# A change to a kernel

A Trainium2 kernel in raw Bass. Each change is traced through the code before it is run; then its result is given, and at the end why.

## The inputs

From the reference program:

~~~python
kernel_name = 'mk_conv_attn_hybrid_d4_conv_nchw512_r4_ca5826'
~~~

The reference program's inputs, by name, type and shape:

~~~text
x: float32 [4, 128, 16, 32]
L0_conv_w_qkv: float32 [128, 384]
L0_conv_b_qkv: float32 [384]
L0_conv_w_out: float32 [128, 128]
L0_conv_b_out: float32 [128]
L0_conv_gamma1: float32 [128]
L0_conv_beta1: float32 [128]
L0_conv_gamma2: float32 [128]
L0_conv_beta2: float32 [128]
L1_conv_Wq: float32 [192, 128]
L1_conv_Wk: float32 [192, 128]
L1_conv_Wv: float32 [128, 128]
L1_conv_Wout: float32 [128, 128]
L1_conv_bout: float32 [128]
L2_attn_in_proj_weight: float32 [384, 128]
L2_attn_in_proj_bias: float32 [384]
L2_attn_out_weight: float32 [128, 128]
L2_attn_out_bias: float32 [128]
L2_ffn_W1: float32 [512, 128]
L2_ffn_b1: float32 [512]
L2_ffn_W2: float32 [512, 512]
L2_ffn_b2: float32 [512]
L2_ffn_W3: float32 [128, 512]
L2_ffn_b3: float32 [128]
L3_attn_Wq: float32 [128, 128]
L3_attn_Wk: float32 [128, 128]
L3_attn_Wv: float32 [128, 128]
L3_attn_Wff1: float32 [128, 128]
L3_attn_bff1: float32 [128]
L3_attn_Wff2: float32 [128, 128]
L3_attn_bff2: float32 [128]
L3_ffn_gate_w: float32 [8, 128]
L3_ffn_base_w1: float32 [8, 256, 128]
L3_ffn_spline_w1: float32 [8, 256, 128, 8]
L3_ffn_scaler_w1: float32 [8, 256, 128]
L3_ffn_base_w2: float32 [8, 256, 128]
L3_ffn_spline_w2: float32 [8, 256, 128, 8]
L3_ffn_scaler_w2: float32 [8, 256, 128]
L3_ffn_base_w3: float32 [8, 128, 256]
L3_ffn_spline_w3: float32 [8, 128, 256, 8]
L3_ffn_scaler_w3: float32 [8, 128, 256]
~~~

## The kernel

This version passes the check below. Parts that the changes do not touch are left out, as marked.

~~~python
from contextlib import ExitStack
import numpy as np
import concourse.bass as bass
from concourse import mybir
F32 = mybir.dt.float32
BF16 = mybir.dt.bfloat16
F16 = mybir.dt.float16
ALU = mybir.AluOpType
ACT = mybir.ActivationFunctionType
AX = mybir.AxisListType
B = 4
C = 128
# ... lines 13 to 20 left out
NE = 8
FF = 256
NB = 8
NF = NB + 1
# ... lines 25 to 37 left out
class Signals:
    def __init__(self, nc, stage):
        self.nc, self.stage, self.sem, self.per, self.n = nc, stage, {}, {}, {}
# ... lines 41 to 44 left out
    def up(self, ins, name, by=1):
        ins.then_inc(self.sem[name], by)
        self.n[name] += by
    def seq(self, eng, ins, name, i=None):
        self.up(ins, name)
        self.wait(eng, name, self.n[name], i)
    def wait(self, eng, name, n, i=None):
        if i is None:
            if n > 0:
                eng.wait_ge(self.sem[name], n)
        elif self.per[name]:
            eng.wait_ge(self.sem[name], i * self.per[name] + n)
# ... lines 57 to 59 left out
def layer_norm_pe(pe, sg, ones, src, sq, mean_ps, var_ps, k, i, src_sig, src_n):
    sg.wait(pe, src_sig, src_n, i)
    sg.up(pe.matmul(mean_ps, ones, src, start=True, stop=True), "ln_mean")
    sg.wait(pe, "ln_sq", k, i)
    sg.up(pe.matmul(var_ps, ones, sq, start=True, stop=True), "ln_var")
# ... lines 65 to 68 left out
    sg.up(act.activation(sd, var_ps, ACT.Sqrt, bias=eps), "ln_sd")
def layer_norm_dve(dve, sg, src, xc, sd, mean_ps, dst, k, i, gamma=None, beta=None):
    sg.wait(dve, "ln_mean", k, i)
    sg.seq(dve, dve.tensor_tensor(xc, src, mean_ps, ALU.subtract), "ln_cent", i)
    sg.wait(dve, "ln_sd", k, i)
    sg.seq(dve, dve.reciprocal(sd, sd), "dve_step", i)
    if gamma is None:
        sg.seq(dve, dve.tensor_tensor(dst, xc, sd, ALU.mult), "ln_out", i)
    else:
        sg.seq(dve, dve.tensor_tensor(xc, xc, sd, ALU.mult), "dve_step", i)
        sg.seq(dve, dve.tensor_scalar(dst, xc, gamma, beta, ALU.mult, ALU.add), "ln_out", i)
def inverse_root_act(act, sg, sd, var_ps, eps, var_sig, n, done):
    sg.wait(act, var_sig, n)
    sg.up(act.activation(sd, var_ps, ACT.Sqrt, bias=eps), done)
def global_attention(nc, t):
    UNITS, TASKS = HEADS * QT, 2 * B
    GROUPS = 4
    with ExitStack() as ctx:
# ... lines 87 to 90 left out
        sg = Signals(nc, "global")
        sg.add(ga_loads=0, ga_loads_sp=0, x_load=0, preset=0, zeros=0, zero_rows=0, ew_load=0, ew_scaled=0, ew_store=0,
# ... lines 93 to 104 left out
        rr, oT, on = sb("rr", [P, S]), sb("oT", [P, S]), sb("on", [P, S])
# ... lines 106 to 113 left out
        raw = ExpertWeights(sb, 0)
# ... lines 115 to 118 left out
        a = t.dram
# ... lines 120 to 139 left out
        def _(sp):
            for b in range(B):
                sg.up(sp.dma_start(xb[b][:], x_dram[b]), "x_load", 16)
            for dst, src in loads[0::2]:
                sg.up(sp.dma_start(dst, src), "ga_loads_sp", 16)
        @block.gpsimd
        def _(pool):
            for dst, src in loads[1::2]:
                sg.up(pool.dma_start(dst, src), "ga_loads", 16)
# ... lines 149 to 155 left out
            raw.load(pool, a, NE - 1, sg, "ew_load")
# ... lines 157 to 161 left out
            raw.store(pool, t, NE - 1, sg, "ew_store")
            sg.wait(pool, "ew_store", 16 * ExpertWeights.STORES)
# ... lines 164 to 319 left out
        def _(act):
# ... lines 321 to 330 left out
            def projected(n, name, dst, p):
                l, k = layer(n), 0 if name == "qm" else 2
                if name == "qm":
# ... lines 334 to 337 left out
                    sg.up(act.activation(dst[n % 2][p][:], pM[:], ACT.Identity, scale=scaled(p), **more), "qm")
                else:
# ... lines 340 to 342 left out
                    sg.up(act.activation(dst[n % 3][p][:], pM[:], ACT.Identity, scale=mask(p), bias=bias0[:, 2 + p:3 + p] if l == 0 else mark(p)), "khat")
# ... lines 344 to 388 left out
        def _(dve):
# ... lines 390 to 468 left out
                    sg.up(dve.tensor_scalar(on[:], xc[0][:], cols[:, 5:6], cols[:, 6:7], ALU.mult, ALU.add), "on")
# ... lines 470 to 488 left out
            for n in range(TASKS + 2):
                for u in range(UNITS):
# ... lines 491 to 500 left out
                    if n == TASKS and u >= 22:
                        if u == 22:
                            sg.wait(dve, "ew_load", 16 * ExpertWeights.LOADS)
                        for k in range(3 * (u - 22), min(3 * (u - 22) + 3, ExpertWeights.PARTS)):
                            ins = raw.scale(dve, k)
# ... lines 506 to 514 left out
def batch_attention(nc, t):
    with ExitStack() as ctx:
# ... lines 517 to 520 left out
        sg = Signals(nc, "batch")
        sg.add(ba_loads=0, zs_done=1, qkv_ps=B, qkv_done=B, ba_step=4 * B + 6, ba_shift=1, ba_exp=1, attn_done=B, ot_ps=1,
               ot_done=1, proj_ps=1, x3_done=1)
# ... lines 524 to 533 left out
        a = t.dram
# ... lines 535 to 538 left out
        def _(sp):
            for dst, src in loads:
                sg.up(sp.dma_start(dst, src), "ba_loads", 16)
# ... lines 542 to 583 left out
                    ins = dve.tensor_tensor(sc[:, b], sc[:, b], mx[:, b:b + 1, :].to_broadcast([P, B, HEADS]), ALU.subtract)
                    if b < B - 1:
                        sg.seq(dve, ins, "ba_step", i)
                sg.seq(dve, ins, "ba_shift", i)
                sg.wait(dve, "ba_exp", 1, i)
                sg.seq(dve, dve.tensor_reduce(rs[:], bykey, AX.X, ALU.add), "ba_step", i)
                sg.seq(dve, dve.reciprocal(rs[:], rs[:]), "ba_step", i)
                for b in range(B):
                    sg.seq(dve, dve.tensor_tensor(prod[:].rearrange("p (k h d) -> p k h d", k=B, h=HEADS),
                                                  values.rearrange("p k (h d) -> p k h d", d=DH),
                                                  sc[:, b].rearrange("p k (h o) -> p k h o", o=1).to_broadcast([P, B, HEADS, DH]),
                                                  ALU.mult), "ba_step", i)
                    sg.seq(dve, dve.tensor_reduce(o[:, b, :], prod[:].rearrange("p (k c) -> p c k", k=B), AX.X, ALU.add), "ba_step", i)
                    ob = o[:, b, :].rearrange("p (h d) -> p h d", d=DH)
                    sg.seq(dve, dve.tensor_tensor(ob, ob, rs[:, b, :].rearrange("p (h o) -> p h o", o=1).to_broadcast([P, HEADS, DH]),
                                                  ALU.mult), "attn_done", i)
                sg.wait(dve, "proj_ps", 1, i)
                sg.seq(dve, dve.scalar_tensor_tensor(out=tile(t.x3), in0=pp[:].rearrange("p (b n) -> p b n", b=B), scalar=bo[:, 0:1],
                                                     in1=tile(t.x2), op0=ALU.add, op1=ALU.add), "x3_done", i)
        for name in sg.per:
            if sg.per[name]:
                sg.check(name)
def flow(nc, t):
    NV = KH * B
    GROUPS = [(0, 1), (2, 3)]
    G = len(GROUPS)
    LIFT = 4096.0
    BLOCKS = [("h", 1, 1), ("h", 1, 2), ("h", 0, 2), ("h", 0, 1), ("h", 1, 0), ("l", 0, 3), ("h", 0, 0), ("l", 1, 0), ("l", 1, 1),
              ("l", 1, 2), ("l", 0, 0), ("h", 2, 0), ("h", 3, 1), ("l", 0, 1), ("h", 3, 0), ("h", 2, 1), ("l", 2, 0), ("l", 2, 1),
              ("l", 3, 0), ("l", 3, 1), ("l", 1, 3), ("l", 0, 2), ("l", 3, 2), ("h", 3, 2), ("h", 3, 3), ("l", 2, 3), ("l", 2, 2),
              ("h", 2, 2), ("l", 3, 3), ("h", 0, 3), ("h", 2, 3), ("h", 1, 3)]
    with ExitStack() as ctx:
        def sb(name, shape, dt=F32):
            return ctx.enter_context(nc.sbuf_tensor(name, shape, dt))
        sg = Signals(nc, "flow")
        sg.add(fl_loads=0, y_mm=0, y_step=0, y_act=0, w13_ps=0, w13_done=0, v_ps=0, prep=0, part=0, rest=0,
               ones_set=0, wm_ps=0, zeros=0, cleared=0, scales=0, large_set=0, k_ps=0, slope=0, states=0)
        sg.add(ew_load=0, ew_scaled=1, ew_store=0)
        step = dict(u1=4 * G, h1=8 * G, lo1=4 * G, u2=4 * G, h2=8 * G, lo2=4 * G, copied=4, seed1=4, seed2=4, base=6, hsum=3, hist=1)
        sg.add(**{name: UN * k for name, k in step.items()})
        sg.add(ready=0, turned=0)
        def wait(eng, name, n, w):
            sg.wait(eng, name, w * step[name] + n)
        def turn(eng):
            eng.wait_ge(sg.sem["ready"], 2)
            eng.drain()
        w1, w3n, w2f, w13f, w3 = sb("w1", [P, HID]), sb("w3n", [P, HID]), sb("w2f", [P, KH, HID]), sb("w13f", [P, KH, HID]), sb("w3", [P, KH, C])
        W2, W13 = sb("W2", [P, NP, KH, HID], F16), sb("W13", [P, NP, KH, HID], F16)
        W2D, W13D = sb("W2D", [P, KH, HID], F16), sb("W13D", [P, KH, HID], F16)
        b1, b2, b3 = sb("b1", [P, KH]), sb("b2", [P, KH]), sb("b3", [P, 1])
        yc, ysq, ysd, y0, b3dt = sb("yc", [P, B]), sb("ysq", [P, B]), sb("ysd", [P, B]), sb("y0", [P, B]), sb("b3dt", [P, 1])
        wb3, hb = sb("wb3", [P, KH]), sb("hb", [P, NV])
        r, y1, b2s, zero = sb("r", [P, 4, NV]), sb("y1", [P, NV]), sb("b2s", [P, NV]), sb("zero", [P, B], F16)
        third, minus, twice, base = sb("third", [P, NV]), sb("minus", [P, NV]), sb("twice", [P, NV]), sb("base", [P, NV])
        wmax, wpow, winv, wdiag = sb("wmax", [P, 2]), sb("wpow", [2, 1]), sb("winv", [2, 1]), sb("wdiag", [2, 4])
        wscale, wup, unscale2, coefs = sb("wscale", [P, 2]), sb("wup", [P, 2]), sb("unscale2", [P, 1]), sb("coefs", [P, 3])
        wtop, large = sb("wtop", [P, 1]), sb("large", [P, 1], mybir.dt.int32)
        COEFS = [c * WLOW / WMAX for c in (DT / 2, DT, DT / 6)]
        H1, H2 = sb("H1", [P, NV, 3], F16), sb("H2", [P, NV, 3], F16)
        h1, h2 = sb("h1", [P, NV, 3]), sb("h2", [P, 4, NV, 3])
        L1, L2 = sb("L1", [P, NV, 3], F16), sb("L2", [P, NV, 3], F16)
        inner, outer, both = sb("inner", [P, NV]), sb("outer", [P, NV]), sb("both", [P, NV])
        hist = sb("hist_h", [P, KH, S, B])
        slope, Y, ones1 = sb("slope_d", [P, S, B]), sb("Y", [P, B, S]), sb("ones1", [P, S])
        raw = ExpertWeights(sb, "f")
        p1, p2 = (ctx.enter_context(nc.psum_tensor(n, [P, KH, S], F32)) for n in ("p1", "p2"))
        pw = [p1[:, n, :] for n in range(2)]
        py, pv = p2[:, 0, :], p2[:, 1, :]
        cols = lambda x, q: x[:, B * q[0]:B * q[-1] + B]
        mb = lambda x: x.rearrange("p (m b) -> p m b", b=B)
        flat = lambda x: x.rearrange("p n s -> p (n s)")
        sums = lambda x: x[:, :, 0:B]
        splits = [(w2f[:], lambda q: W2[:, q]), (w13f[:], lambda q: W13[:, q])]
        a = t.dram
        col = lambda ap: ap.rearrange("(p o) -> p o", o=1)
        loads = [(w1[:], a["ff_w1"]), (w3n[:], a["L2_ffn_W3"]), (w2f[:], a["ff_w2"]), (w3[:], a["ff_w3"]), (b1[:], a["ff_b1"]),
                 (b3[:], col(a["L2_ffn_b3"]))] + [(b2[:, m:m + 1], col(a["L2_ffn_b2"][P * m:P * m + P])) for m in range(KH)]
        block = ctx.enter_context(nc.Block())
        @block.sync
        def _(sp):
# ... lines 664 to 673 stand in the diff
            sg.up(pool.memset(minus[:], -4.0 / 3.0), "ones_set")
            sg.up(pool.memset(hist[:, :, STEPS:S, :], 0.0), "ones_set")
            sg.up(pool.memset(zero[:], 0.0), "zeros")
            for x in (H1, H2):
                sg.up(pool.memset(x[:, :, 1], LIFT), "zeros")
                sg.up(pool.memset(x[:, :, 2], 0.0), "zeros")
            sg.up(pool.memset(h1[:, :, 1], 0.0), "zeros")
            sg.up(pool.memset(h1[:, :, 2], -1.0), "zeros")
            for e in range(4):
                sg.up(pool.memset(h2[:, e, :, 1], 0.0), "zeros")
                sg.up(pool.memset(h2[:, e, :, 2], -1.0), "zeros")
            sg.wait(pool, "ones_set", 3)
            with pool.Fori(0, STEPS // UN) as i:
                turn(pool)
                for w in range(UN):
                    wait(pool, "copied", 1, w)
                    sg.seq(pool, pool.tensor_tensor(third[:], r[:, 3, :], minus[:], ALU.mult), "base")
                    sg.seq(pool, pool.tensor_tensor(third[:], third[:], r[:, 3, :], ALU.add), "base")
                    sg.seq(pool, pool.tensor_tensor(third[:], third[:], hb[:], ALU.add), "base")
                    wait(pool, "copied", 3, w)
                    sg.seq(pool, pool.tensor_tensor(twice[:], r[:, 1, :], r[:, 1, :], ALU.add), "base")
                    sg.seq(pool, pool.tensor_tensor(twice[:], twice[:], r[:, 0, :], ALU.add), "base")
                    sg.up(pool.tensor_tensor(base[:], twice[:], third[:], ALU.add), "base")
                    wait(pool, "h2", 6 * G, w)
                    sg.seq(pool, pool.tensor_tensor(inner[:], h2[:, 1, :, 0], h2[:, 2, :, 0], ALU.add), "hsum")
                    wait(pool, "h2", 8 * G, w)
                    sg.seq(pool, pool.tensor_tensor(outer[:], h2[:, 0, :, 0], h2[:, 3, :, 0], ALU.add), "hsum")
                    sg.seq(pool, pool.tensor_tensor(both[:], inner[:], outer[:], ALU.add), "hsum")
                    sg.up(pool.tensor_tensor(hist[:, :, bass.ds(UN * i + w, 1), :].rearrange("p m o b -> p m (o b)"), mb(both[:]),
                                             mb(inner[:]), ALU.add), "hist")
                    if w == 0:
                        pool.sem_clear(sg.sem["ready"])
                for name in step:
                    pool.wait_ge(sg.sem[name], UN * step[name])
                pool.drain()
                for name in step:
                    pool.sem_clear(sg.sem[name])
                pool.drain().then_inc(sg.sem["ready"], 2)
                pool.drain().then_inc(sg.sem["turned"], 1)
        def product(pe, w, e, out, W, WD, H, L, high, low, done):
            left, owed, high_in, low_in = [2 * KH] * KH, list(GROUPS), 0, 0
            for part, k, m in BLOCKS:
                group = next(n for n, q in enumerate(GROUPS) if k in q) + 1
                if part == "h" and group > high_in:
                    wait(pe, high, 2 * (G * e + group) - 1, w)
                    high_in = group
                if part == "l" and group > low_in:
                    wait(pe, low, G * e + group, w)
                    low_in = group
                left[m] -= 1
                columns = slice(B * k, B * k + B)
                terms = [(W[:, q, k, P * m:P * m + P], H[:, columns, 0]) for q in range(NP)] if part == "h" else [
                    (WD[:, k, P * m:P * m + P], L[:, columns, 1])]
                for n, (weights, x) in enumerate(terms):
                    ins = pe.matmul(out[:, m, 0:B], weights, x, start=False, stop=(left[m] == 0 and n == len(terms) - 1), skip_group_check=True)
                if owed and all(left[c] == 0 for c in owed[0]):
                    sg.up(ins, done)
                    owed.pop(0)
            assert not owed
        @block.tensor
        def _(pe):
            sg.wait(pe, "fl_loads", 16 * len(loads))
            sg.up(pe.matmul(py[:, 0:B], t.ones[:], t.x3[:, :, 0], start=True, stop=True), "y_mm")
            sg.wait(pe, "y_act", 1)
            sg.up(pe.matmul(py[:, 0:B], t.ones[:], ysq[:], start=True, stop=True), "y_mm")
            for k in range(KH):
                if k >= 2:
                    sg.wait(pe, "w13_done", k - 1)
                sg.up(pe.matmul(pw[k % 2], w3n[:, P * k:P * k + P], w1[:], start=True, stop=True), "w13_ps")
            sg.wait(pe, "y_step", 3)
            for m in range(KH):
                pe.matmul(pv[:, B * m:B * m + B], w1[:, P * m:P * m + P], y0[:], start=True, stop=True)
            for m in range(KH):
                ins = pe.matmul(pv[:, NV + m:NV + m + 1], w1[:, P * m:P * m + P], b3[:], start=True, stop=True)
            sg.up(ins, "v_ps")
            sg.wait(pe, "scales", 2)
            sg.up(pe.transpose(py[0:2, :P], wmax[:], t.ident[:]), "wm_ps")
            sg.wait(pe, "scales", 8)
            sg.up(pe.matmul(py[:, 0:4], t.ones[0:2, :], wdiag[:], start=True, stop=True), "wm_ps")
            sg.wait(pe, "rest", 2)
# ... lines 754 to 775 left out
        def _(act):
# ... lines 777 to 791 left out
            for n, (wd, whole) in enumerate(((W2D, W2), (W13D, W13))):
                sg.wait(act, "part", n + 1)
                sg.up(act.activation(wd[:], whole[:, 0], ACT.Copy, scale=1.0 / LIFT), "part")
# ... lines 795 to 801 left out
                            for n, q in enumerate(GROUPS):
                                wait(act, "u1", G * (e - 1) + n + 1, w)
                                for x in (H1, h1):
                                    sg.up(act.activation(mb(cols(x[:, :, 0], q)), sums(p1[:, q[0]:q[-1] + 1]), ACT.Tanh, scale=factor[c]), "h1")
                            if e == 0:
                                wait(act, "hsum", 0, w)
                            wait(act, "seed1", e + 1, w)
                            for n, q in enumerate(GROUPS):
                                wait(act, "u2", G * e + n + 1, w)
                                for x in (H2[:, :, 0], h2[:, e, :, 0]):
                                    sg.up(act.activation(mb(cols(x, q)), sums(p2[:, q[0]:q[-1] + 1]), ACT.Tanh, scale=scale), "h2")
            sg.wait(act, "large_set", 1)
            is_large = act.value_load(large[0:1, 0:1], min_val=0, max_val=1)
            counted = dict(sg.n)
            with act.If(is_large == 0):
                steps(WLOW / WMAX, COEFS)
            sg.n.update(counted)
            with act.Else():
                steps(unscale2[:, 0:1], [coefs[:, n:n + 1] for n in range(3)])
        @block.vector
        def _(dve):
            sg.wait(dve, "y_mm", 1)
            sg.seq(dve, dve.tensor_tensor(yc[:], t.x3[:, :, 0], py[:, 0:B], ALU.subtract), "y_step")
            sg.wait(dve, "y_act", 2)
            sg.seq(dve, dve.reciprocal(ysd[:], ysd[:]), "y_step")
            sg.seq(dve, dve.tensor_tensor(y0[:], yc[:], ysd[:], ALU.mult), "y_step")
            sg.wait(dve, "v_ps", 1)
            wide = lambda x: x.rearrange("p (m o) -> p m o", o=1).to_broadcast([P, KH, B])
            sg.seq(dve, dve.tensor_copy(wb3[:], pv[:, NV:NV + KH]), "prep")
            sg.seq(dve, dve.tensor_scalar(b3dt[:], b3[:], DT, None, ALU.mult), "prep")
            sg.seq(dve, dve.tensor_tensor(mb(y1[:]), mb(pv[:, 0:NV]), wide(b1[:]), ALU.add), "prep")
            sg.seq(dve, dve.tensor_reduce(wmax[:, 0:1], w2f[:].rearrange("p k n -> p (k n)"), AX.X, ALU.max, apply_absolute_value=True), "scales")
            sg.wait(dve, "w13_done", KH)
            sg.seq(dve, dve.tensor_reduce(wmax[:, 1:2], w13f[:].rearrange("p k n -> p (k n)"), AX.X, ALU.max, apply_absolute_value=True), "scales")
            sg.wait(dve, "wm_ps", 1)
            sg.seq(dve, dve.tensor_reduce(wpow[:], py[0:2, 0:P], AX.X, ALU.max), "scales")
            sg.seq(dve, dve.tensor_scalar(wpow[:], wpow[:], WLOW, None, ALU.max), "scales")
            bits = lambda x: x.bitcast(mybir.dt.int32)
            sg.seq(dve, dve.tensor_scalar(bits(wpow[:]), bits(wpow[:]), 255 << 23, None, ALU.bitwise_and), "scales")
            sg.seq(dve, dve.tensor_scalar(bits(winv[:]), bits(wpow[:]), -1, 254 << 23, ALU.mult, ALU.add), "scales")
            for n, x in enumerate((wpow, winv)):
                sg.seq(dve, dve.tensor_scalar(wdiag[:, 2 * n:2 * n + 2], t.ident[0:2, 0:2], x[:, 0:1], None, ALU.mult), "scales")
            sg.wait(dve, "wm_ps", 2)
            sg.seq(dve, dve.tensor_reduce(wtop[:], py[:, 0:2], AX.X, ALU.max), "prep")
            sg.seq(dve, dve.tensor_scalar(large[:], wtop[:], WLOW / C, None, ALU.is_gt), "large_set")
            sg.seq(dve, dve.tensor_scalar(wscale[:], py[:, 2:4], C * WMAX, None, ALU.mult), "scales")
            sg.seq(dve, dve.tensor_scalar(wup[:], py[:, 2:4], C * WMAX, None, ALU.mult), "scales")
            sg.seq(dve, dve.tensor_scalar(unscale2[:], py[:, 0:1], C / WMAX, None, ALU.mult), "scales")
            for n, c in enumerate((DT / 2, DT, DT / 6)):
                sg.seq(dve, dve.tensor_scalar(coefs[:, n:n + 1], py[:, 1:2], C / WMAX * c, None, ALU.mult), "scales")
            sg.seq(dve, dve.tensor_scalar(mb(hb[:]), wide(wb3[:]), wup[:, 1:2], None, ALU.mult), "prep")
            sg.seq(dve, dve.tensor_scalar(mb(b2s[:]), wide(b2[:]), wup[:, 0:1], None, ALU.mult), "prep")
            for x, n in ((w2f[:], 0), (w13f[:], 1)):
                sg.seq(dve, dve.tensor_scalar(x, x, wscale[:, n:n + 1], None, ALU.mult), "scales")
            for q in range(NP - 1):
                for n, (full, split) in enumerate(splits):
                    sg.wait(dve, "part", 2 * q + n + 1)
                    sg.seq(dve, dve.tensor_tensor(full, full, split(q), ALU.subtract), "rest")
            sg.wait(dve, "part", 2 * NP)
            sg.wait(dve, "cleared", 2)
            dve.tensor_scalar(sums(p1), mb(y1[:]), wup[:, 1:2], 6.0 / DT, ALU.mult, ALU.mult).then_inc(sg.sem["ready"], 1)
            dve.tensor_copy(sums(p2), mb(b2s[:])).then_inc(sg.sem["ready"], 1)
            sg.wait(dve, "zeros", 5 + 2 + 8)
            def low(H, h, L, layer, e, n, w):
                wait(dve, f"h{layer}", 2 * (G * e + n + 1), w)
                sg.up(dve.tensor_tensor_scan(flat(cols(L, GROUPS[n])), flat(cols(H, GROUPS[n])), flat(cols(h, GROUPS[n])), -1.0, ALU.mult, ALU.add), f"lo{layer}")
            with dve.Fori(0, STEPS // UN) as i:
                turn(dve)
                for w in range(UN):
                    for e in range(4):
                        for n in range(G):
                            low(H1, h1, L1, 1, e, n, w)
                        before = r[:, (e + 3) % 4, :]
                        sg.up(dve.tensor_copy(mb(before), sums(p1)), "copied")
                        wait(dve, "copied", e + 1, w)
                        if e < 3:
                            seed = dve.scalar_tensor_tensor(out=sums(p1), in0=mb(r[:, 3, :]), scalar=(1.0 / 3.0, 1.0 / 3.0, 1.0 / 6.0)[e], in1=mb(hb[:]), op0=ALU.mult, op1=ALU.add)
                        else:
                            wait(dve, "base", 6, w)
                            seed = dve.scalar_tensor_tensor(out=sums(p1), in0=mb(r[:, 2, :]), scalar=2.0, in1=mb(base[:]), op0=ALU.mult, op1=ALU.add)
# ... lines 882 to 888 stand in the diff
                        for n in range(G):
                            low(H2, h2[:, e], L2, 2, e, n, w)
                        sg.up(dve.tensor_copy(sums(p2), mb(b2s[:])), "seed2")
            BLK = S // 4
            for j in range(4):
                sg.wait(dve, "k_ps", j + 1)
                sg.seq(dve, dve.tensor_scalar(slope[:, BLK * j:BLK * j + BLK, :].rearrange("p s b -> p (s b)"), pw[j % 2],
                                              DT / 6, b3dt[:, 0:1], ALU.mult, ALU.add), "slope")
            sg.seq(dve, dve.tensor_copy(Y[:, :, 0], y0[:]), "states")
            for b in range(B):
                sg.seq(dve, dve.tensor_tensor_scan(Y[:, b, 1:S], ones1[:, 0:STEPS], slope[:, 0:STEPS, b], y0[:, b:b + 1],
                                                   ALU.mult, ALU.add), "states")
            sg.seq(dve, dve.tensor_tensor(t.x4[:], t.x3[:], Y[:], ALU.add), "states")
        for name in sg.per:
            if sg.per[name]:
# ... lines 904 to 909 stand in the diff
    def load(self, eng, dram, e, sg, loaded):
        first, second = self.first, self.second
        whole = lambda n: dram[n][e]
        halves = lambda n: whole(n).rearrange("p (k x) -> p k x", k=2)
        for w in range(2):
            sg.up(eng.dma_start(first[:, w, 0:NB, :].rearrange("p c o -> p (c o)"), whole(f"spline{w + 1}")), loaded, 16)
            sg.up(eng.dma_start(first[:, w, NB, :], whole(f"base{w + 1}")), loaded, 16)
            sg.up(eng.dma_start(self.s12[:, w, :], whole(f"scaler{w + 1}")), loaded, 16)
# ... lines 918 to 923 stand in the diff
            x = first[:, n % 2, n // 2, :]
            return dve.tensor_tensor(x, x, self.s12[:, n % 2, :], ALU.mult)
        if n < 3 * NB:
            x = second[:, :, n - 2 * NB, :]
            return dve.tensor_tensor(x, x, self.s3[:], ALU.mult)
        x = (first if n == 3 * NB else second)[:, :, NB, :]
        return dve.tensor_scalar(x, x, 0.5, None, ALU.mult)
    def scale_half(self, dve, n, k):
        first, second = self.first, self.second
        if n < 2 * NB:
            x = first[:, n % 2, n // 2, C * k:C * k + C]
            return dve.tensor_tensor(x, x, self.s12[:, n % 2, C * k:C * k + C], ALU.mult)
        if n < 3 * NB:
            x = second[:, k, n - 2 * NB, :]
            return dve.tensor_tensor(x, x, self.s3[:, k, :], ALU.mult)
        x = (first if n == 3 * NB else second)[:, k, NB, :]
        return dve.tensor_scalar(x, x, 0.5, None, ALU.mult)
    def store(self, eng, t, e, sg, stored):
        whole = lambda x: x[e]
        sg.up(eng.dma_start(whole(t.w12_scaled), self.first[:].rearrange("p w c o -> p (w c o)")), stored, 16)
        sg.up(eng.dma_start(whole(t.w3_scaled), self.second[:].rearrange("p k c o -> p (k c o)")), stored, 16)
def window_attention(nc, t):
    with ExitStack() as ctx:
        def sb(name, shape, dt=F32):
            return ctx.enter_context(nc.sbuf_tensor(name, shape, dt))
        def ps(name):
            return ctx.enter_context(nc.psum_tensor(name, [P, S], F32))
        R = DIL
        sg = Signals(nc, "window")
        sg.add(wa_loads=0, vzero=0, xb_done=1, dve_step=3, ln_mean=2, ln_var=2, ln_sq=2, ln_sd=2, ln_cent=2, ln_out=2,
               wq_ps=1, wk_ps=1, wv_ps=1, wq_done=1, wk_done=1, wv_done=1, wqm=HEADS, wscore=HEADS, wmask=HEADS, wmax=2 * HEADS,
               wprob=HEADS, wpadw=HEADS, wsum=3 * HEADS, wnorm=HEADS, wtrans=HEADS, wcopy=HEADS, wpv=HEADS, wo_done=1,
               f_ps=1, f_done=1, g_ps=1, g_done=1, x5_done=1, logit_ps=1, wa_end=3)
        xb, z, xc, sq, sd = (sb("w" + n, [P, S]) for n in ("xb", "z", "xc", "sq", "sd"))
        qT, kT, xa, f, g, x5, z5 = (sb("w" + n, [P, S]) for n in ("qT", "kT", "xa", "f", "g", "x5", "z5"))
        qm = [sb(f"wqm{n}", [P, S]) for n in range(2)]
        V = sb("wV", [P, R, HEADS * VW])
        sc = [sb(f"wsc{n}", [P, R, P]) for n in range(2)]
        PT = [sb(f"wPT{n}", [P, R, P]) for n in range(2)]
        m, padw, rs = ([sb(f"w{name}{n}", [P, R]) for n in range(2)] for name in ("m", "padw", "rs"))
        w = {n: sb("wa_" + n, [P, C]) for n in ("q", "k", "v", "f1", "f2")}
        bias, gate, band, pads = sb("wa_bias", [P, 2]), sb("wa_gate", [P, NE]), sb("wa_band", [P, P]), sb("wa_pads", [P, 2])
        pS, pT, pM = [ps("wpS0"), ps("wpS1")], [ps("wpT0"), ps("wpT1")], [ps(f"wpM{n}") for n in range(3)]
        pO = ps("wpO")
        a = t.dram
        col = lambda ap: ap.rearrange("(p o) -> p o", o=1)
        loads = [(w["q"][:], a["L3_attn_Wq"]), (w["k"][:], a["L3_attn_Wk"]), (w["v"][:], a["L3_attn_Wv"]), (w["f1"][:], a["L3_attn_Wff1"]),
                 (w["f2"][:], a["L3_attn_Wff2"]), (bias[:, 0:1], col(a["L3_attn_bff1"])), (bias[:, 1:2], col(a["L3_attn_bff2"])),
                 (gate[:], a["gate_t"]), (band[:], a["c_band"]), (pads[:], a["c_pads"])]
        res = lambda x, r: x[:, r:S:R]
        one = lambda ap: ap.rearrange("p (o s) -> p o s", o=1)
        block = ctx.enter_context(nc.Block())
        @block.sync
        def _(sp):
            for dst, src in loads:
                sg.up(sp.dma_start(dst, src), "wa_loads", 16)
        @block.gpsimd
        def _(pool):
            sg.up(pool.memset(V[:], 0.0), "vzero")
        @block.tensor
        def _(pe):
            sg.wait(pe, "wa_loads", 16 * len(loads))
            with pe.Fori(0, B) as i:
                layer_norm_pe(pe, sg, t.ones[:], xb[:], sq[:], pM[0][:], pM[1][:], 1, i, "xb_done", 1)
                sg.wait(pe, "ln_out", 1, i)
                sg.up(pe.matmul(pM[0][:], w["q"][:], z[:], start=True, stop=True), "wq_ps")
                sg.up(pe.matmul(pM[1][:], w["k"][:], z[:], start=True, stop=True), "wk_ps")
                for r in range(R):
                    ins = pe.matmul(pM[2][:, r * P:(r + 1) * P], res(z, r), w["v"][:], start=True, stop=True)
                sg.up(ins, "wv_ps")
                def score(h):
                    sg.wait(pe, "wqm", h + 1, i)
                    if h == 0:
                        sg.wait(pe, "wk_done", 1, i)
                    if h >= 2:
                        sg.wait(pe, "wmask", h - 1, i)
                    for r in range(R):
                        ins = pe.matmul(pS[h % 2][:, r * P:(r + 1) * P], res(qm[h % 2], r), res(kT, r), start=True, stop=True)
                    sg.up(ins, "wscore")
                def weigh(h):
# ... lines 1004 to 1116 left out
def experts(nc, t, out_dram):
# ... lines 1118 to 1122 left out
    with ExitStack() as ctx:
# ... lines 1124 to 1127 left out
        sg = Signals(nc, "experts")
# ... lines 1129 to 1132 left out
        sem = sg.sem
        I32 = mybir.dt.int32
        W12, W3 = [sb(f"W12_{n}", [P, 2, NF, FF]) for n in range(2)], [sb(f"W3_{n}", [P, 2, NF, C]) for n in range(2)]
        FX, F2 = [sb(f"FX{n}", [P, NF, TWO]) for n in range(2)], sb("F2", [P, NF, 2, TILE])
# ... lines 1137 to 1152 left out
        a = t.dram
# ... lines 1154 to 1171 left out
        def _(sp):
            for dst, src in ((cen[:], a["c_centres"]), (tri[:], a["c_tri"]), (steps[:], a["c_steps"])):
                sp.dma_start(dst, src).then_inc(sem["ex_const"], 16)
            sp.wait_ge(sem["idx_done"], 1)
            which = {}
            def load_first(n):
                which[n] = sp.value_load(expert[0:1, n:n + 1], min_val=0, max_val=NE - 1)
                sp.dma_start(W12[n % 2][:].rearrange("p w c o -> p (w c o)"),
                             t.w12_scaled[bass.ds(which[n], 1)].rearrange("o p x -> (o p) x")).then_inc(sem[f"w12_load{n % 2}"], 16)
            def load_second(n):
                sp.dma_start(W3[n % 2][:].rearrange("p w c o -> p (w c o)"),
                             t.w3_scaled[bass.ds(which[n], 1)].rearrange("o p x -> (o p) x")).then_inc(sem[f"w3_load{n % 2}"], 16)
            def load_rows(m):
                sp.dma_start(xs[m % 2][:], t.rows_in[TWO * m:TWO * m + TWO].rearrange("(q p) c -> p q c", p=P)).then_inc(sem[f"xs_load{m % 2}"], 16)
            def store(n):
                sp.wait_ge(sem["ys_done"], n + 1)
                sp.dma_start(t.rows_out[TILE * n:TILE * n + TILE].rearrange("(q p) c -> p q c", p=P), ys[:]).then_inc(sem["ys_stored"], 16)
# ... lines 1189 to 1191 left out
            sp.wait_ge(sem["scattered"], 16 * 2 * NT)
            load_rows(0)
            load_rows(1)
            for n in range(NT_E):
                if n + 1 < NT_E:
                    if n:
                        sp.wait_ge(sem["l2_ps"], n)
                    load_second(n + 1)
                if n % 2 == 0 and n // 2 + 2 < MACROS:
                    sp.wait_ge(sem["xz_ps"], n // 2 + 1)
                    load_rows(n // 2 + 2)
                if n + 2 < NT_E:
                    sp.wait_ge(sem["l1_ps"], 2 * n + 2)
                    load_first(n + 2)
                if n:
                    store(n - 1)
            store(NT_E - 1)
            for b in range(B):
                sp.wait_ge(sem["x6_done"], b + 1)
                sp.dma_start(out_dram[:, b, :], t.x5[:, b, :]).then_inc(sem["final"], 16)
            sp.wait_ge(sem["final"], 16 * B)
# ... lines 1213 to 1228 left out
        def _(pe):
# ... lines 1230 to 1246 left out
            def first(n):
# ... lines 1248 to 1255 left out
                for w in range(2):
                    for o in range(2):
                        for f in range(NF):
                            ins = pe.matmul(ph[w][n % 2][:, TILE * o:TILE * o + TILE], W12[n % 2][:, w, f, P * o:P * o + P],
                                            FX[m % 2][:, f, TILE * (n % 2):TILE * (n % 2) + TILE], start=(f == 0), stop=(f == NF - 1),
                                            skip_group_check=True)
                    ins.then_inc(sem["l1_ps"], 1)
            def second(n):
# ... lines 1264 to 1266 left out
                for at, f in enumerate([NB] + list(range(NB))):
# ... lines 1268 to 1274 left out
                    ins.then_inc(sem["l2_used" if at < NF - 1 else "l2_ps"], 1)
# ... lines 1276 to 1284 left out
            first(0)
            for n in range(NT_E):
                if n + 1 < NT_E:
                    first(n + 1)
                if n:
                    result(n - 1)
                second(n)
# ... lines 1292 to 1301 left out
        def _(act):
# ... lines 1303 to 1322 left out
            def item(k, src, f):
                if k >= D:
                    act.wait_ge(sem["feat"], k + 1 - D)
                act.activation(dist[k % D][:], src, ACT.Abs, scale=2.5, bias=cen[:, f:f + 1]).then_inc(sem["abs_done"], 1)
# ... lines 1327 to 1372 left out
        def _(dve):
# ... lines 1374 to 1403 left out
            src = 0
            for by in (1, 2, 4, 8):
                dve.tensor_copy(run[1 - src][:, 0:by], run[src][:, 0:by])
                step(dve.tensor_tensor(run[1 - src][:, by:NT], run[src][:, by:NT], run[src][:, 0:NT - by], ALU.add))
                src = 1 - src
            total = run[src][:, NT - 1, :]
# ... lines 1410 to 1424 left out
            step(dve.tensor_tensor(run[src][:], run[src][:], cnt[:], ALU.subtract))
            step(dve.scalar_tensor_tensor(out=run[src][:], in0=begins[:].rearrange("p (o e) -> p o e", o=1).to_broadcast([P, NT, NE]),
                                          scalar=float(TILE), in1=run[src][:], op0=ALU.mult, op1=ALU.add))
            step(dve.tensor_tensor(run[src][:], run[src][:], pt[:, 0:NT * NE].rearrange("p (n e) -> p n e", e=NE), ALU.add))
            for j in range(2):
                step(dve.tensor_tensor(run[1 - src][:], run[src][:], pick[:, j], ALU.mult))
                step(dve.tensor_reduce(slot_f[:, j], run[1 - src][:], AX.X, ALU.add))
            step(dve.tensor_copy(slots[:], slot_f[:].rearrange("p j n -> p (j n)")))
            dve.sem_inc(sem["idx_done"], 1)
            def finish(k, dst, used, n):
# ... lines 1435 to 1437 left out
                dve.tensor_tensor(dst, sq[k % D][:], dist[k % D][:], ALU.add if on_act(k) else ALU.subtract).then_inc(sem["feat"], 1)
# ... lines 1439 to 1447 left out
            for n in range(NT_E):
                for f in range(NB):
                    target[start_of[n] + f] = (f2(f), "l2_used" if f < NB - 1 else "l2_ps", (NF - 1) * (n - 1) + f + 2 if f < NB - 1 else n)
# ... lines 1451 to 1481 left out
            for n in range(NT_E):
                dve.wait_ge(sem["g_tanh"], n + 1)
                dve.wait_ge(sem["g_done"], n + 1)
                if n:
                    dve.wait_ge(sem["l2_used"], (NF - 1) * (n - 1) + 1)
# ... lines 1487 to 1547 left out
def conv_attn_hybrid(nc, dram, out_dram):
    t = Stage()
    t.dram = dram
    with ExitStack() as ctx:
# ... lines 1552 to 1557 left out
        t.w12_scaled = nc.dram_tensor("w12_scaled", (NE, P, 2 * NF * FF), F32).ap()
        t.w3_scaled = nc.dram_tensor("w3_scaled", (NE, P, 2 * NF * C), F32).ap()
# ... lines 1560 to 1565 left out
def laid_out(x):
# ... lines 1567 to 1576 left out
    for n in (1, 2):
        a[f"spline{n}"] = x[f"L3_ffn_spline_w{n}"].transpose(0, 2, 3, 1).reshape(NE, P, -1)
        a[f"base{n}"] = x[f"L3_ffn_base_w{n}"].transpose(0, 2, 1)
        a[f"scaler{n}"] = x[f"L3_ffn_scaler_w{n}"].transpose(0, 2, 1)
    for n in ("spline", "base", "scaler"):
# ... lines 1582 to 1584 left out
def kernel(**inputs):
# ... lines 1586 to 1588 left out
    arrays, dram = {}, {}
    for name, v in {**laid_out({n: np.asarray(v) for n, v in inputs.items()}), **shape_constants()}.items():
        v = np.ascontiguousarray(v)
        arrays["in_" + name] = v
        dram[name] = nc.dram_tensor("in_" + name, v.shape, mybir.dt.from_np(v.dtype), kind="ExternalInput").ap()
    out = nc.dram_tensor("out_x", (B, C, S), F32, kind="ExternalOutput").ap()
    conv_attn_hybrid(nc, dram, out.rearrange("b c s -> c b s"))
    r = _run(nc, [arrays], core_ids=[0])
    return r.results[0]["out_x"].reshape(B, C, 16, 32)
~~~

## The check

Each version is built for the chip and then run in the instruction-level simulator with its race detector on. The run must end, and the outputs must be finite and agree with the reference within bounds. A version can fail by a data race, a semaphore race, a deadlock, NaN or inf, wrong values, a read of memory that it has not written, or a refusal by the build. The simulator fills memory that was never written with NaN and refuses most reads of bytes that still belong to an earlier tile.

## Change 1, to the kernel above

~~~diff
--- before.py
+++ after.py
@@ -664,10 +664,9 @@
             for dst, src in loads:
                 sg.up(sp.dma_start(dst, src), "fl_loads", 16)
             for e in range(STEPS // UN):
-                raw.load(sp, t.dram, e, sg, "ew_load")
+                raw.load_slowly(sp, t.dram, e, sg, "ew_load")
                 sg.wait(sp, "ew_scaled", e + 1)
-                raw.store(sp, t, e, sg, "ew_store")
-                sg.wait(sp, "ew_store", 16 * ExpertWeights.STORES * (e + 1))
+                raw.store_slowly(sp, t, e, sg, "ew_store")
         @block.gpsimd
         def _(pool):
             sg.up(pool.memset(ones1[:], 1.0), "ones_set")
@@ -882,7 +881,7 @@
                         sg.up(seed, "seed1")
                         if e == 1 and 4 <= w < 4 + 2 * ExpertWeights.PARTS:
                             if w == 4:
-                                dve.wait_ge(sg.sem["ew_load"], i * (16 * ExpertWeights.LOADS) + 16 * ExpertWeights.LOADS)
+                                dve.wait_ge(sg.sem["ew_load"], i * (16 * ExpertWeights.SLOW_LOADS) + 16 * ExpertWeights.SLOW_LOADS)
                             ins = raw.scale_half(dve, (w - 4) // 2, w % 2)
                             if w == 3 + 2 * ExpertWeights.PARTS:
                                 sg.up(ins, "ew_scaled")
@@ -904,6 +903,7 @@
                 sg.check(name)
 class ExpertWeights:
     LOADS, STORES, PARTS = 9, 2, 3 * NB + 2
+    SLOW_LOADS = 3 * (NB + 2)
     def __init__(self, sb, n):
         self.first, self.second = sb(f"raw12_{n}", [P, 2, NF, FF]), sb(f"raw3_{n}", [P, 2, NF, C])
         self.s12, self.s3 = sb(f"raw_s12_{n}", [P, 2, FF]), sb(f"raw_s3_{n}", [P, 2, C])
@@ -918,6 +918,31 @@
         sg.up(eng.dma_start(second[:, :, 0:NB, :].rearrange("p k c o -> p k (c o)"), halves("spline3")), loaded, 16)
         sg.up(eng.dma_start(second[:, :, NB, :], halves("base3")), loaded, 16)
         sg.up(eng.dma_start(self.s3[:], halves("scaler3")), loaded, 16)
+    def load_slowly(self, eng, dram, e, sg, loaded):
+        def piece(dst, src):
+            sg.wait(eng, loaded, sg.n[loaded])
+            sg.up(eng.dma_start(dst, src), loaded, 16)
+        whole = lambda n: dram[n][e]
+        halves = lambda n: whole(n).rearrange("p (k x) -> p k x", k=2)
+        for w in range(2):
+            for c in range(NB):
+                piece(self.first[:, w, c, :], whole(f"spline{w + 1}")[:, FF * c:FF * c + FF])
+            piece(self.first[:, w, NB, :], whole(f"base{w + 1}"))
+            piece(self.s12[:, w, :], whole(f"scaler{w + 1}"))
+        for c in range(NB):
+            piece(self.second[:, :, c, :], halves("spline3")[:, :, C * c:C * c + C])
+        piece(self.second[:, :, NB, :], halves("base3"))
+        piece(self.s3[:], halves("scaler3"))
+    def store_slowly(self, eng, t, e, sg, stored):
+        def piece(dst, src):
+            sg.wait(eng, stored, sg.n[stored])
+            sg.up(eng.dma_start(dst, src), stored, 16)
+        first, second = self.first[:].rearrange("p w c o -> p (w c o)"), self.second[:].rearrange("p k c o -> p (k c o)")
+        for n in range(2 * NF):
+            piece(t.w12_scaled[e][:, FF * n:FF * n + FF], first[:, FF * n:FF * n + FF])
+        for n in range(NF):
+            piece(t.w3_scaled[e][:, FF * n:FF * n + FF], second[:, FF * n:FF * n + FF])
+        sg.wait(eng, stored, sg.n[stored])
     def scale(self, dve, n):
         first, second = self.first, self.second
         if n < 2 * NB:
~~~

### Trace

1. The hunks in order.
 - Hunk 1, SP queue of `flow`: `raw.load` becomes `raw.load_slowly`, `raw.store` becomes `raw.store_slowly`, and the explicit `ew_store` wait goes. Buffers `raw12_f`, `raw3_f`, `raw_s12_f`, `raw_s3_f`; DRAM `w12_scaled`, `w3_scaled`; semaphores `ew_load`, `ew_store`.
 - Hunk 2, DVE: the threshold at `w == 4` uses `SLOW_LOADS` in place of `LOADS`.
 - Hunk 3: the constant `SLOW_LOADS = 3 * (NB + 2)`.
 - Hunk 4: the two new methods, which cut the spline loads and the stores into pieces and issue every DMA behind a `sg.wait` on the method's semaphore. No PSUM, no new tile.

2. Count of loads. Does the number of increments equal the DVE threshold? With NB = 8, each `w` issues 8 spline pieces, 1 base and 1 scaler, so 10; two trips give 20. The third group, `second`, gives 8 + 1 + 1 = 10. The total is 30, and `SLOW_LOADS` is 3 * 10 = 30. One expert therefore adds 480 to `ew_load`. DVE waits for `i * 480 + 480`: 480 at i = 0, 1920 at i = 3, 3360 at i = 6 if `STEPS // UN` is 7. The definitions of `STEPS` and `UN` are left out, but `NE - 1` = 7 is the expert that `global_attention` handles alone, which fits. The counts agree for any trip number.

3. The waits inside `load_slowly`. `sg.wait(eng, loaded, sg.n[loaded])` passes i = None, so it emits `wait_ge` only for n > 0. For e = 0 the first piece has no wait, the second waits for 16, the thirtieth for 464. For e = 1 the first waits for 480, the next for 496. Each value is reached only when all pieces issued before it have completed, since `up` adds 16 per issued piece. Is `sg.n` disturbed by others? `Signals` is made fresh for "flow", and the ACT block's `counted = dict(sg.n)` and `sg.n.update(counted)` only restore counts there; the printed SP block is written out earlier and no other printed line increments `ew_load`. The Trainium skill's DMA page warns that two DMAs in flight on one semaphore can fill each other's count. Here at most one is in flight, and DVE waits only on the full sum, so that hazard is absent.

4. Can a load of e+1 meet the DVE wait for e, or raise the semaphore around it? SP issues the next load only after `sg.wait(sp, "ew_scaled", e + 1)`. That increment comes from the last `scale_half`, which DVE executes after its own wait at w = 4. DVE's wait is therefore passed before any further increment. Closed by that line.

5. Load addresses. `whole("spline1")` is [128, 2048] from `transpose(0, 2, 3, 1).reshape(NE, P, -1)`. Piece c takes columns 256c to 256c+255 into `first[:, w, c, :]`, [128, 256]. The old form wrote `first[:, w, 0:NB, :]` flattened as `(c o)`, so c = 0 gives 0:256, c = 4 gives 1024:1280, c = 7 gives 1792:2048: the same bytes. Base and scaler go to `first[:, w, 8, :]` and `s12[:, w, :]` as before. For the third group, `halves("spline3")` is [128, 2, 1024]; piece c takes 128c to 128c+127 of each half into `second[:, :, c, :]`, [128, 2, 128]. The last is 896:1024. The old flattening `p k c o -> p k (c o)` gives the same map. The layout lines for the third group are left out, but both forms read it through the same view. Every byte of `first`, `second`, `s12`, `s3` that `scale_half` reads is written. Partitions stay in dim 0.

6. Store addresses. `first` flattened has 2 * 9 * 256 = 4608 columns; 18 pieces of 256 run 0:256, then at n = 9 2304:2560, to 4352:4608. `second` has 2 * 9 * 128 = 2304 columns; 9 pieces of 256 end at 2048:2304 exactly. Is 256 a wrong stride for a tensor whose inner size is C = 128? The slice uses the same offsets on both sides, so a piece merely holds two rows of 128. The DRAM tensors are declared (NE, P, 2 * NF * FF) and (NE, P, 2 * NF * C), so `[e]` is [128, 4608] and [128, 2304]. Nothing falls outside and nothing is left uncovered.

7. The removed wait. It kept the load of e+1 from overwriting `first` and `second` while the store read them, and kept the kernel's later `experts` stage from reading unfinished stores. `store_slowly` has 27 pieces, 432 per expert, and ends with `sg.wait(eng, stored, sg.n[stored])`: 432 at e = 0, 1728 at e = 3, 3024 at e = 6. Since `sg.n` already includes the last piece, this covers all stores. The load of e+1 follows it on the same SP sequencer, and the DMA page says that semaphore waits are performed by the issuing sequencer before dispatch. The constant `STORES = 2` remains used only by the Pool queue of `global_attention`, whose `raw.store` still issues two DMAs; likewise `LOADS` = 9 still matches `raw.load`.

8. Scaling against stores. Does `ew_scaled` cover all 52 `scale_half` instructions? Lines `w` = 4 to 55 issue them at e == 1; the last signals when w = 3 + 52 = 55. The Trainium skill's VectorE page warns that a following DVE instruction's read can be stale, but here each half touches its own piece, and many other DVE instructions with semaphore waits lie between consecutive halves. The DVE queue is strict FIFO; each half's successors include waited seeds and copies, so the earlier halves have finished before w = 55. The printed change leaves this alone.

9. Deadlock. At i = 0, DVE blocks at w = 4 until 30 serial loads land. SP's load of expert 0 depends on nothing but its own completions. At i = 1, DVE waits for 960, which SP reaches after `ew_scaled` >= 1 (sent at w = 55 of i = 0) and 27 stores; neither depends on DVE's later work. The loop-turn protocol clears only the names in `step` and `ready`; `ew_load`, `ew_scaled` and `ew_store` are not among them, so the cumulative thresholds survive. `ew_scaled=1` gets one increment per written loop body, as `check` expects; the other two have per = 0 and are not checked.

10. Build legality. All pieces are plain fp32 copies from SP with contiguous inner runs of 512 or 1024 bytes and 128 partitions, no cast. Each has few descriptors, far below 65,535 per engine. Semaphore values rise to 3360, against about 1008 before; the Trainium skill does not state a ceiling, and no printed line sets one. SBUF is unchanged.

11. Weighing. No fault was found. The riskiest new access is the first piece of expert e+1 written over `first` while the last store of e might still read it; the closing `sg.wait(eng, stored, sg.n[stored])` orders it. The load count of 30 matches the DVE threshold. The forecast is a pass, with a slight residue for the higher semaphore values.

Verdict before the run: it passes the check (chance of passing: 94 in 100).

### Result

The version passed the check. It also gave the right result on a Trainium2 chip.

## Why change 1 passed

A near version failed with a semaphore race:

~~~text
SemaphoreRace: SP (I-3907) waits for semaphore $119 flow_ew_load >= 16, which can be met by SP (I-3904) (incremented it to 16) and also by SP (I-3905) (incremented it to 32): on hardware the wait may pass after either.
~~~

From that version to this one:

~~~diff
--- before.py
+++ after.py
@@ -921,5 +921,5 @@
     def load_slowly(self, eng, dram, e, sg, loaded):
         def piece(dst, src):
-            sg.wait(eng, loaded, max(0, sg.n[loaded] - 16))
+            sg.wait(eng, loaded, sg.n[loaded])
             sg.up(eng.dma_start(dst, src), loaded, 16)
         whole = lambda n: dram[n][e]
@@ -936,5 +936,5 @@
     def store_slowly(self, eng, t, e, sg, stored):
         def piece(dst, src):
-            sg.wait(eng, stored, max(0, sg.n[stored] - 16))
+            sg.wait(eng, stored, sg.n[stored])
             sg.up(eng.dma_start(dst, src), stored, 16)
         first, second = self.first[:].rearrange("p w c o -> p (w c o)"), self.second[:].rearrange("p k c o -> p (k c o)")
~~~

The easiest place to break was the counting of pieces on one shared semaphore. `piece` runs `sg.wait(eng, loaded, sg.n[loaded])` before each DMA, so the third load waits for 32, the sum of the two already issued, and only one load is ever in flight.

The near version waited for `max(0, sg.n[loaded] - 16)`. Its first two loads had no wait, and the third waited for 16 with both in flight. The message says just this: `flow_ew_load >= 16` could be met by I-3904, which brought it to 16, or by I-3905, which brought it to 32. The rule comes from the message, and the skill's DMA page agrees: two DMAs in flight on one semaphore can fill each other's count. `store_slowly` had the same subtraction; its race is likely but was not reported.

The rest holds by count. Each expert makes 3 * (8 + 2) = 30 loads, 480 increments, and DVE waits for `i * 480 + 480`. The next load waits for `ew_scaled` and for the closing `sg.wait(eng, stored, sg.n[stored])`, which replaces the removed store wait and covers 27 stores, 432 per expert.

The trace in hindsight. The forecast was right. Step 3 decided it: each wait equals everything issued, so at most one load is in flight; step 7 did the same only for the closing wait of the stores. Step 11 is false where it says "the last store of e might still read it" of `first`. The last store piece reads columns 2048:2304 of `second`; the pieces from `first` are already complete through the waits of later pieces. Without the closing wait, no wait on `ew_store` would stand between that store and the later loads into `second`, nor, for the last expert of the loop, between it and the later reader of `w3_scaled` (not run). The seven trips of steps 2, 7 and 10 rest on left-out `STEPS` and `UN`. The result settles step 10's doubt about higher semaphore values, in the simulator and on the chip.

To carry over. When a transfer is cut into DMAs that share one semaphore, check that each increment issued before an intermediate wait is either counted by that wait or ordered after the increments that it counts, and that the consumer's threshold equals the new number of pieces times 16.
